# A change to a kernel

A Trainium2 kernel in raw Bass. Each change is traced through the code before it is run; then its result is given, and at the end why.

## The inputs

The reference program's inputs, by name, type and shape:

~~~text
x: float32 [4, 1024, 256]
ctx_1024: float32 [4, 154, 256]
mask_BxSxS2_if1: int32 [4, 1024, 154]
L0_attn_Wd_q_w: float32 [256, 128]
L0_attn_Wd_q_b: float32 [128]
L0_attn_Wu_q_w: float32 [128, 256]
L0_attn_Wu_q_b: float32 [256]
L0_attn_Wq_r_w: float32 [128, 256]
L0_attn_Wq_r_b: float32 [256]
L0_attn_Wk_r_w: float32 [256, 256]
L0_attn_Wk_r_b: float32 [256]
L0_attn_Wd_kv_w: float32 [256, 128]
L0_attn_Wd_kv_b: float32 [128]
L0_attn_Wu_k_w: float32 [128, 256]
L0_attn_Wu_k_b: float32 [256]
L0_attn_Wu_v_w: float32 [128, 256]
L0_attn_Wu_v_b: float32 [256]
L0_attn_Wo_w: float32 [256, 256]
L0_attn_Wo_b: float32 [256]
L0_xattn_W0: float32 [256, 256]
L0_xattn_b0: float32 [256]
L0_xattn_W1: float32 [256, 256]
L0_xattn_b1: float32 [256]
L0_xattn_W2: float32 [256, 256]
L0_xattn_b2: float32 [256]
L0_xattn_W3: float32 [256, 256]
L0_xattn_b3: float32 [256]
L0_ffn_choice_w: float32 [8, 256]
L0_ffn_w1: float32 [8, 256, 512]
L0_ffn_w2: float32 [8, 512, 256]
~~~

## The kernel

This version passes the check below. Parts that the changes do not touch are left out, as marked.

~~~python
from contextlib import ExitStack
import numpy as np
import concourse.bass as bass
from concourse import mybir
F32 = mybir.dt.float32
BF16 = mybir.dt.bfloat16
I32 = mybir.dt.int32
U32 = mybir.dt.uint32
ALU = mybir.AluOpType
ACT = mybir.ActivationFunctionType
AX = mybir.AxisListType
P = 128
B, S, D = 4, 1024, 256
H = 16
HD = D // H
SK = 154
SKR = SK - P
T = S // P
C = D // P
N = 512
HALVES = S // N
LAT = 128
E, F = 8, 512
CAP = S * 2 // E
EPS = 1e-5
TERMS = [(0, 0), (0, 1), (0, 2), (1, 0), (1, 1), (2, 0)]
KQ = HD * len(TERMS)
KM = KQ + 3
# ... lines 29 to 31 left out
G = 2
TILES = G * HALVES
NG = H // G
V32 = 32
# ... lines 36 to 57 left out
class Place:
    def __init__(self, plan, b=0):
        self.plan, self.b, self.nth, self.waited = plan, b, plan.nth, {}
    def made(self, upto):
        before = 0 if self.plan is FIRST else self.b * len(EACH.items) + len(FRONT)
        return before + (upto + START)
    def taken(self, engine, upto):
        ahead = 10 ** 6
        before = (0 if self.plan is FIRST
                  else self.b * EACH.taken(engine, ahead) + FIRST.taken(engine, ahead))
        return before + (self.plan.taken(engine, upto) + START)
# ... lines 69 to 72 left out
                   else ("kx", 0) if i == 8 else ("qx", i - 9))
        return self.nth(name, n)
PIECES = 13
RING = 4
PIECES_OF = [len(range(i, PIECES, RING)) for i in range(RING)]
# ... lines 78 to 98 stand in the diff
    had = {}
    for n, (what, unit) in enumerate(order):
        if what == "st":
            if n > last_max and len(free) == 2:
                free = [0, 1, 2] + free
# ... lines 104 to 108 left out
TURN_SELF, TURN_CROSS = 3, 4
START = 2
COPIED = 16
BITS = 30
AT_ONCE = 2
TRIES = 2 ** AT_ONCE - 1
# ... lines 115 to 127 stand in the diff
def decoder_block(nc, a, out):
    ctx = ExitStack()
    with ctx:
        def sb(name, shape, dt=F32):
            return ctx.enter_context(nc.sbuf_tensor(name, shape, dt))
# ... lines 133 to 136 left out
        PS = ctx.enter_context(nc.psum_tensor("banks", [P, 8, N], F32))
        q_parts = dram("q_parts", (3, D, S), BF16)
        k_parts = dram("k_parts", (3, D, S), BF16)
        kx_parts = dram("kx_parts", (P, 3, C, SK), BF16)
        x2_rows = dram("x2_rows", (B * S, D), F32)
        acc_rows = dram("acc_rows", (B * S, D), F32)
        ident = sb("ident", [P, P])
        identb = sb("identb", [P, P], BF16)
# ... lines 145 to 147 left out
        cosT = sb("cosT", [P, S])
        sinT = sb("sinT", [P, S])
# ... lines 150 to 165 left out
        oT = sb("oT", [P, NG, N])
        early = oT[:, :, :].rearrange("p g n -> p (g n)")
        mask_i = early[:, 0:T * SK].bitcast(I32).rearrange("p (t k) -> p t k", k=SK)
        xT = sb("xT", [P, C, S])
        cxT = sb("cxT", [P, C, SK])
        maskb = sb("maskb", [P, T, 160], BF16)
        pT = sb("pT", [P, 4, N])
        ctkv = sb("ctkv", [P, S])
        z = sb("z", [P, T, D])
        iota_f = z[:, 0, :]
        full = sb("full", [P, 2, N])
        rest = sb("rest", [P, 2, N])
        part = sb("part", [P, RING, 3, N], BF16)
        qst = sb("qst", [P, H, S], BF16)
        kst = sb("kst", [P, H, S], BF16)
        kxst = sb("kxst", [P, H, 160], BF16)
        V = sb("V", [P, T, H, V32])
        Vx = sb("Vx", [P, H, V32])
        Vr = sb("Vr", [P, NG, V32])
        mh = sb("mh", [P, 2, T, G, HALVES])
        nmf = sb("nmf", [P, T, G])
        nmr = sb("nmr", [P, T, G])
        nmp = sb("nmp", [P, 2, T, 3 * G], BF16)
        nmT = sb("nmT", [3 * G, 2, S], BF16)
# ... lines 190 to 203 left out
        by_cos = room_k[:, 2 * T * D:2 * T * D + C * N].rearrange("p (c n) -> p c n", c=C)
        by_sin = room_k[:, 2 * T * D + C * N:2 * T * D + 2 * C * N].rearrange("p (c n) -> p c n", c=C)
        cx = room_k[:, 3 * T * D:3 * T * D + 2 * D].rearrange("p (t d) -> p t d", d=D)
        ctq = room_k[:, 3 * T * D + 2 * D:3 * T * D + 2 * D + S]
        q_room = qst[:, :, :].rearrange("p h n -> p (h n)").bitcast(F32)
        k_room = kst[:, :, :].rearrange("p h n -> p (h n)").bitcast(F32)
        v_room = V[:, :, :, :].rearrange("p t h n -> p (t h n)")
# ... lines 211 to 299 left out
        s_nm = sem("minus_max_ready")
        s_nt = sem("minus_max_turned")
        s_ne = sem("minus_max_rows_ready")
        s_nl = [sem(f"minus_max_loaded{i}") for i in range(2)]
# ... lines 304 to 323 left out
        from_one = [s_xb, s_item, s_mask, s_p2, s_evd, s_eva, s_x2, s_nt, s_ne, s_gt, s_y, s_si, s_te, s_ye,
                    s_pk, s_pe2] + s_pw + s_nl
        @blk.sync
        def _(sp):
            for semaphore in from_one:
                sp.sem_inc(semaphore, START)
            def load_x(b):
                if not isinstance(b, int):
                    wait_apart(sp, s_pu, (b - 1) * ST_ALL + ST_SELF)
                sp.dma_start(x[:, :, :], ROWS_P(a["x"][bass.ds(b * S, S), :])).then_inc(s_x, 16)
                sp.dma_start(cx[:, 0, :], a["ctx"][bass.ds(b * SK, P), :]).then_inc(s_x, 16)
                sp.dma_start(cx[0:SKR, 1, :], a["ctx"][bass.ds(b * SK + P, SKR), :]).then_inc(s_x, 16)
            def load_residual(b):
                sp.dma_start(xb[:, :, :], ROWS_P(a["x"][bass.ds(b * S, S), :])).then_inc(s_xl, 16)
            def load_mask(b):
                sp.dma_start(mask_i[:, :, :], a["mask"][bass.ds(b * S, S), :].rearrange("(t p) d -> p t d", p=P)
# ... lines 340 to 352 left out
            ):
                for dst, src in loads:
                    sp.dma_start(dst, src).then_inc(semaphore, 16)
            load_mask(0)
            load_residual(0)
            def store_piece(b, i, dst, cols):
                sp.wait_ge(s_p4, b * PIECES + i + 1)
                for k in range(3):
                    sp.dma_start(dst[k], part[:, i % RING, k, 0:cols]).then_inc(s_pw[i % RING], 16)
            def stored(b, i):
                wait_apart(sp, *[w for r in range(RING) for w in (
                    s_pw[r], 48 * (b * PIECES_OF[r] + len(range(r, i + 1, RING))) + START)])
            def rows_of(parts, c, half):
                rows = parts.rearrange("k (h c d) n -> k c h d n", c=C, d=HD // C)
                return [rows[k, c, :, :, half * N:(half + 1) * N] for k in range(3)]
            def load_stack(dst, parts, mc, which, s):
# ... lines 369 to 379 stand in the diff
            def load_q(b):
                stored(b, 3)
                load_stack(qst, q_parts, 0, 0, s_ql[0])
            def store_keys(b):
# ... lines 384 to 387 left out
                sp.dma_start(kst[KQ:KM, :, :].rearrange("p h (a n) -> p (h a) n", n=P),
                             onesb[0:KM - KQ, :].rearrange("p (a n) -> p a n", a=1).to_broadcast(
                                 [KM - KQ, H * T, P])).then_inc(s_on, 16)
                load_stack(qst, q_parts, 1, 0, s_ql[1])
                store_piece(b, 8, [kx_parts[:, k, :, :].rearrange("p c n -> p (c n)") for k in range(3)], C * SK)
                stored(b, 8)
                for c in range(C):
                    for t, term in enumerate(TERMS):
# ... lines 396 to 403 stand in the diff
                wait_apart(sp, s_ql[0], b * 192 + 96, s_ql[1], b * 192 + 96)
                for i in range(9, 13):
                    mc, half = (i - 9) // 2, (i - 9) % 2
                    store_piece(b, i, [q_parts[k, mc * P:(mc + 1) * P, half * N:(half + 1) * N]
                                       for k in range(3)], N)
                    if i % 2 == 0:
# ... lines 410 to 416 stand in the diff
                    load_mask(b + 1)
                    wait_apart(sp, s_ql[0], b * 192 + 192, s_ql[1], b * 192 + 192, s_kl[0], b * 96 + 96,
                               s_kl[1], b * 96 + 96, s_kx, b * 192 + 192)
                    store_front(b + 1, range(6))
                    load_q(b + 1)
                    store_keys(b + 1)
                    wait_apart(sp, s_evd, at.taken("D", at.nth("yx", 3) + 1))
                    load_residual(b + 1)
                wait_apart(sp, s_ln, (b * 2 + 2) * T)
                sp.dma_start(ROWS_P(x2_rows[bass.ds(b * S, S), :]), z[:, :, :]).then_inc(s_x2, 16)
# ... lines 427 to 432 left out
            with sp.Fori(0, B - 1) as b:
                rest_of_batch(b, True)
            rest_of_batch(B - 1, False)
            sp.wait_ge(s_pu, B * ST_ALL)
            def load_expert(e, i):
                sp.dma_start(we1[i], a["w1"][bass.ds(e, 1), :, :].rearrange("a (c p) f -> p (a c) f", p=P)
                             ).then_inc(s_we[i], 16)
                sp.dma_start(we2[i], a["w2"][bass.ds(e, 1), :, :].rearrange("a (c p) d -> p (a c) d", p=P)
# ... lines 441 to 443 left out
            with sp.Fori(0, E // 2 - 1) as i:
                for half in range(2):
                    wait_apart(sp, s_y, i * UNITS + B * (half + 1) + START)
                    load_expert(i * 2 + 2 + half, half)
            def load_sum(b):
                sp.wait_ge(s_sc[b], E * 32 + COPIED)
                sp.dma_start(fin[b][:, :, :], ROWS_P(acc_rows[b * S:(b + 1) * S, :])).then_inc(s_al[b], 16)
            for b in range(B - 1):
                load_sum(b)
            for b in range(B):
                if b == 1:
                    load_sum(B - 1)
                for half, done in enumerate((s_fv, s_fl)):
                    tiles = slice(half * T // 2, (half + 1) * T // 2)
                    sp.wait_ge(done, b + 1)
                    sp.dma_start(ROWS_P(out[b * S:(b + 1) * S, :])[:, tiles, :],
                                 fin[b][:, tiles, :]).then_inc(s_out, 16)
            sp.wait_ge(s_out, 2 * B * 16)
            sp.wait_ge(s_x2, B * 16 + START)
        @blk.gpsimd
        def _(pool):
            steps = [0]
            def link(ins):
                steps[0] += 1
                ins.then_inc(s_pool, 1)
                pool.wait_ge(s_pool, steps[0])
            link(pool.memset(ident[:, :], 0.0))
            link(pool.affine_select(out=ident[:, :], in_=ident[:, :], compare_op=ALU.not_equal, fill=1.0,
                                    base=0, pattern=[[-1, P]], channel_multiplier=1))
            link(pool.memset(tri[:, :], 0.0))
            link(pool.affine_select(out=tri[:, :], in_=tri[:, :], compare_op=ALU.is_ge, fill=1.0,
                                    base=0, pattern=[[-1, P]], channel_multiplier=1))
            link(pool.iota(iota_f, pattern=[[1, CAP]], base=0, channel_multiplier=0,
                           allow_small_or_imprecise_dtypes=True))
            link(pool.tensor_copy(iota[:, :], iota_f))
            link(pool.tensor_copy(identb[:, :], ident[:, :]))
            link(pool.memset(onesb[:, :], 1.0))
            link(pool.iota(lane[:, :], pattern=[[0, 1]], base=0, channel_multiplier=1,
                           allow_small_or_imprecise_dtypes=True))
            pool.memset(mhalf[:, :], -0.5).then_inc(s_id, 1)
            for tile in (V[:, :, :, :], Vx[:, :, :], Vr[:, :, :]):
                link(pool.memset(tile, 0.0))
            link(pool.memset(V[:, :, :, HD:HD + 1], 1.0))
            link(pool.memset(Vx[:, :, HD:HD + 1], 1.0))
            link(pool.memset(Vr[:, :, HD:HD + 1], 1.0))
            link(pool.memset(kxst[:, :, :], 1.0))
            link(pool.memset(kxst[0:KQ, :, SK:160], 0.0))
            pool.memset(maskb[:, :, SK:160], MASKED).then_inc(s_ms, 1)
            def split(b, i0, i1):
                for i in range(i0, i1 + 1):
                    if i < i1:
                        p, r, cols = i % 2, i % RING, C * SK if i == 8 else N
# ... lines 496 to 498 left out
                        pool.tensor_tensor(rest[:, p, 0:cols], full[:, p, 0:cols], part[:, r, 0, 0:cols],
                                           ALU.subtract).then_inc(s_p2, 1)
                    if i > i0:
                        i -= 1
                        p, r, cols = i % 2, i % RING, C * SK if i == 8 else N
                        pool.wait_ge(s_p3, b * PIECES + i + 1)
                        pool.tensor_tensor(part[:, r, 2, 0:cols], rest[:, p, 0:cols], part[:, r, 1, 0:cols],
                                           ALU.subtract).then_inc(s_p4, 1)
            def rsqrt(b, n):
                for half in range(2):
                    tiles = slice(half * T // 2, (half + 1) * T // 2)
                    pool.wait_ge(s_z, b * 4 + n * 2 + half + 1)
                    pool.tensor_tensor(rstd[:, tiles], ve[:, tiles], mhalf[:, tiles], ALU.pow).then_inc(s_rs, 1)
# ... lines 512 to 539 left out
            pool.wait_ge(s_x2, B * 16 + START)
            for b in range(B):
                rows = slice(b * S, (b + 1) * S)
                pool.dma_start(acc_rows[rows, :], x2_rows[rows, :]).then_inc(s_sc[b], COPIED)
# ... lines 544 to 557 left out
            def experts(i, last):
                for u in range(UNITS):
# ... lines 560 to 563 left out
                    if more:
                        wait_apart(pool, s_gt, i * UNITS + u + 1 + START)
                        gather(b, 1 - half)
                    wait_apart(pool, s_ye, i * UNITS + u + 1 + START, s_sc[b], (i * 2 + half) * 32 + COPIED)
# ... lines 568 to 577 left out
        def _(act):
            def taken_before(at, idx):
                act.wait_ge(s_item, at.made(idx + 1))
            def copy_item(at, idx, dst, cols=N):
                taken_before(at, idx)
                act.activation(dst, PS[:, at.bank(idx), 0:cols], ACT.Copy).then_inc(s_eva, 1)
            def part1(at, b, i, cols):
                p, r = i % 2, i % RING
                act.wait_ge(s_evd, at.taken("D", at.piece(i) + 1))
                act.wait_ge(s_pw[r], 48 * (b * PIECES_OF[r] + (i // RING)) + START)
                act.activation(part[:, r, 0, 0:cols], full[:, p, 0:cols], ACT.Copy).then_inc(s_p1, 1)
            def part2(b, i, cols):
                p = i % 2
                act.wait_ge(s_p2, b * PIECES + i + 1 + START)
                act.activation(part[:, i % RING, 1, 0:cols], rest[:, p, 0:cols], ACT.Copy).then_inc(s_p3, 1)
            def attention(b, n0, units, scale):
                per = units // NG
                banks = BANKS_CROSS if n0 else BANKS_SELF
                for n in range(units + LAG + 1):
                    if n < units:
                        act.wait_ge(s_st, b * ST_ALL + n0 + n + 1)
                        if n0 + n >= 4:
                            act.wait_ge(s_pu, b * ST_ALL + n0 + n - 3)
                        act.activation(pT[:, n % 4, :], PS[:, banks[n], :], ACT.Exp,
                                       scale=scale).then_inc(s_ex, 1)
                    m = n - LAG - 1
                    if m >= 0 and m % per == per - 1:
                        k = m // per
                        act.wait_ge(s_pu, b * ST_ALL + n0 + m + 1)
                        if n0 == 0 and k == 0:
                            act.wait_ge(s_mask, b + 1 + START)
                        act.activation(oT[:, k, :], PS[:, 5 + k % 2, :],
                                       ACT.Copy).then_inc(s_ave, 1)
            def parts(at, b, i0, i1):
                for i in range(i0, i1 + 1):
                    if i < i1:
                        part1(at, b, i, C * SK if i == 8 else N)
                    if i > i0:
                        part2(b, i - 1, C * SK if i == 9 else N)
            def turned_half(at, name):
                for n in (1, 3):
                    copy_item(at, at.nth(name, n), xT[:, n // 2, (n % 2) * N:(n % 2 + 1) * N])
# ... lines 620 to 622 left out
            def rest_of_batch(b, more):
                at = Place(EACH if more else LAST, b)
                turned_half(at, "oT")
                for half in range(2):
                    copy_item(at, at.nth("x1T", 2 * half + 1), xT[:, 1, half * N:(half + 1) * N])
                parts(at, b, 9, 13)
                attention(b, ST_SELF, ST_CROSS, SCALE_CROSS)
# ... lines 630 to 634 left out
                if more:
                    attention(b + 1, 0, ST_SELF, SCALE_SELF)
            parts(Place(FIRST), 0, 0, 9)
            attention(0, 0, ST_SELF, SCALE_SELF)
# ... lines 639 to 641 left out
            with act.Fori(0, E // 2) as i:
                for u in range(UNITS):
                    k = u % 2
                    act.wait_ge(s_y, i * UNITS + u - 1 + START)
                    for fh in range(2):
                        act.wait_ge(s_h, i * UNITS * 2 + 2 * u + fh + 1)
                        act.activation(hT[k][:, 2 * fh:2 * fh + 2, :].rearrange("p f j -> p (f j)"),
                                       PS[:, 2 + 2 * k + fh, :], ACT.Silu).then_inc(s_si, 1)
            for b in range(B):
                act.wait_ge(s_fb, b + 1)
                for t in range(T // 2, T):
# ... lines 653 to 659 stand in the diff
            chain = {"before": 0, "steps": 0}
            def link(ins, how=wait):
                chain["steps"] += 1
                ins.then_inc(s_dve, 1)
                how(dve, s_dve, chain["before"] + chain["steps"])
            def ready(at, idx):
                dve.wait_ge(s_item, at.made(idx + 1))
            def copy_item(at, idx, dst, cols=N):
                ready(at, idx)
                dve.tensor_copy(dst, PS[:, at.bank(idx), 0:cols]).then_inc(s_evd, 1)
            def full_free(b, i):
                dve.wait_ge(s_p2, b * PIECES + max(0, i - 1) + START)
            def roped(at, b, i):
                half, name, c0 = i % 4 // 2, "qk"[i // 4], (2, 6)[i // 4]
                idx = at.nth(name, 4 * half)
                cols = slice(half * N, (half + 1) * N)
                dve.wait_ge(s_evd, at.taken("D", idx))
                for c in range(C):
                    ready(at, idx + c)
                    dve.scalar_tensor_tensor(out=by_cos[:, c, :], in0=PS[:, at.bank(idx + c), :],
                                             scalar=bcol[:, c0 + 2 + c:c0 + 3 + c], in1=cosT[:, cols],
                                             op0=ALU.add, op1=ALU.mult)
                    dve.scalar_tensor_tensor(out=by_sin[:, c, :], in0=PS[:, at.bank(idx + c), :],
                                             scalar=bcol[:, c0 + 2 + c:c0 + 3 + c], in1=sinT[:, cols],
                                             op0=ALU.add, op1=ALU.mult).then_inc(s_evd, 1)
                dve.wait_ge(s_evd, at.taken("D", idx + 2))
                dve.tensor_tensor(by_cos[:, 0, :], by_cos[:, 0, :], by_sin[:, 1, :], ALU.subtract)
                link(dve.tensor_tensor(by_cos[:, 1, :], by_cos[:, 1, :], by_sin[:, 0, :], ALU.add))
                for c in range(C):
                    full_free(b, i + c)
                    ready(at, idx + 2 + c)
# ... lines 691 to 733 stand in the diff
                        dve.wait_ge(s_xb, b * 2 + 2 + START)
                    else:
                        dve.wait_ge(s_x2, b * 16 + START)
                        dve.wait_ge(s_xb, b * 2 + 1 + START)
                for n in range(n0, n1):
                    idx, (chunk, c) = at.nth(name, n), divmod(n, 4)
                    ready(at, idx)
                    heads = PS[:, at.bank(idx), :].rearrange("p (h a k) -> p a h k", a=HALVES, k=V32)
                    sums = rz[:, n % 2, :].rearrange("p (a h) -> p a h", a=HALVES)
                    link(dve.reciprocal(sums, heads[:, :, :, HD]))
                    for a in range(HALVES):
# ... lines 745 to 749 left out
            def residual_sum(at, name, half, meanwhile=None):
                for k in (2 * half, 2 * half + 1):
# ... lines 752 to 759 left out
                    if meanwhile is not None and k % 2 == 0:
                        meanwhile()
                link(ins, wait_apart)
                for t in range(4 * half, 4 * half + 4):
                    ins = dve.bn_aggr(mv[:, t, :], st6[:, t, :])
                link(ins)
                tiles = slice(4 * half, 4 * half + 4)
                dve.tensor_scalar(ve[:, tiles], mv[:, tiles, 1], EPS, None, ALU.add).then_inc(s_z, 1)
            def normalise(b, n, half):
                dve.wait_ge(s_rs, b * 4 + n * 2 + half + 1)
                for t in range(4 * half, 4 * half + 4):
                    dve.tensor_scalar(z[:, t, :], z[:, t, :], mv[:, t, 0:1], rstd[:, t:t + 1],
                                      ALU.subtract, ALU.mult).then_inc(s_ln, 1)
            def turn_in(at):
                for n in range(4):
                    copy_item(at, at.nth("xT", n), xTf[:, n // 2, (n % 2) * N:(n % 2 + 1) * N])
            def latents(at):
                for name, dst, col in (("ctq", ctq, 0), ("ctkv", ctkv, 1)):
                    for half in range(HALVES):
                        idx = at.nth(name, half)
                        ready(at, idx)
                        dve.tensor_scalar(dst[:, half * N:(half + 1) * N], PS[:, at.bank(idx), :],
                                          bcol[:, col:col + 1], None, ALU.add).then_inc(s_evd, 1)
            def turned_half(at, name):
                for n in (0, 2):
                    copy_item(at, at.nth(name, n), xT[:, n // 2, (n % 2) * N:(n % 2 + 1) * N])
            def turn_ctx(at):
                copy_item(at, at.nth("ctxT"), cxT[:, :, :].rearrange("p c n -> p (c n)"), C * SK)
            def values(at, b):
                for k in range(4):
                    idx = at.nth("v", k)
                    ready(at, idx)
                    for t in range(2):
                        ins = dve.tensor_tensor(
                            V[:, 2 * k + t, :, 0:HD],
# ... lines 795 to 811 left out
                for j in range(TILES):
                    rows = slice(V32 * j, V32 * j + SKR)
                    ins = dve.tensor_tensor(
                        Vr[rows, :, 0:HD],
                        PS[rows, at.bank(idx), 0:D].rearrange("p (g j d) -> p g j d", j=G, d=HD)[:, :, j // HALVES, :],
                        brow[rows, 2, :].rearrange("p (g j d) -> p g j d", j=G, d=HD)[:, :, j // HALVES, :], ALU.add)
                ins.then_inc(s_evd, 1)
            def shift_logits(b):
                wait_apart(dve, s_lo, b + 1)
                lgp = PS[:, 6, 0:T * E].rearrange("p (t e) -> p t e", e=E)
                link(dve.tensor_reduce(lgm[:, :], lgp, AX.X, ALU.max))
                dve.tensor_tensor(lg[:, :, :], lgp,
                                  lgm[:, :].rearrange("p (t e) -> p t e", e=1).to_broadcast([P, T, E]),
                                  ALU.subtract).then_inc(s_ls, 1)
            def softmax_experts(b):
                wait_apart(dve, s_le, b + 1)
                link(dve.tensor_reduce(lgs[:, :], lge[:, :, :], AX.X, ALU.add))
                link(dve.reciprocal(lgm[:, :], lgs[:, :]))
                link(dve.tensor_tensor(prob[:, :, bass.ds(b * E, E)], lge[:, :, :],
                                       lgm[:, :].rearrange("p (t e) -> p t e", e=1).to_broadcast([P, T, E]),
                                       ALU.mult))
            def rest_of_batch(b, more):
                at = Place(EACH if more else LAST, b)
                chain["before"], chain["steps"] = b * DVE_STEPS + FIRST_STEPS, 0
# ... lines 836 to 840 left out
                for half in range(2):
                    copy_item(at, at.nth("x1T", 2 * half), xT[:, 0, half * N:(half + 1) * N])
# ... lines 843 to 846 left out
                    c = (i - 9) // 2
                    dve.tensor_scalar(full[:, i % 2, :], PS[:, at.bank(idx), :], bcol[:, 12 + c:13 + c], None,
                                      ALU.add).then_inc(s_evd, 1)
                if more:
# ... lines 851 to 857 stand in the diff
                heads_out(at, b, "ox", 0, T)
                if more:
                    roped(at, b + 1, 6)
                for n in range(4):
                    copy_item(at, at.nth("oxT", n), xT[:, n // 2, (n % 2) * N:(n % 2 + 1) * N])
# ... lines 863 to 867 left out
                for n in range(4):
                    copy_item(at, at.nth("x2T", n), xT[:, n % 2, (n // 2) * N:(n // 2 + 1) * N])
                if more:
                    attention(b + 1, 0, 0, ORDER_NEXT, False)
# ... lines 872 to 874 left out
                assert chain["steps"] == DVE_STEPS - (0 if more else FIRST_STEPS)
# ... lines 876 to 886 left out
            attention(0, 0, 0, ORDER_SELF, False)
            assert chain["steps"] == FIRST_STEPS
# ... lines 889 to 905 left out
            with dve.Fori(0, TURNS) as n:
# ... lines 907 to 918 left out
                dve.tensor_reduce(thr, cand.rearrange("p j n -> p n j"), AX.X, ALU.max).then_inc(s_r, 1)
# ... lines 920 to 935 left out
            link_r(dve.tensor_tensor(pos[:, :, :], prob[:, :, :], picks[:, :, :, 2], ALU.subtract))
            link_r(dve.tensor_copy(picks[:, :, :, 3], pos[:, :, :]))
            link_r(dve.tensor_tensor(picks[:, :, :, 4], pos[:, :, :], picks[:, :, :, 3], ALU.subtract))
# ... lines 939 to 941 left out
            link_r(dve.tensor_scalar(pos[:, :, :], pos[:, :, :], 1.0, None, ALU.subtract))
            def choose(n, e, b):
                wait_apart(dve, s_pk, n - 1 + START)
# ... lines 945 to 948 left out
            def take_choice(e, half, link):
                wait_apart(dve, s_pk, (e + 1) * B + START)
                dve.tensor_copy(picked[:, :, :, :].rearrange("p b j c -> p (b j c)"),
                                PS[:, 1, 0:B * 2 * COLS]).then_inc(s_pe2, 1)
                dve.wait_ge(s_pe2, e + 1 + START)
# ... lines 954 to 962 left out
            def turned(n, k):
                dve.wait_ge(s_gt, n + 1 + START)
                dve.tensor_copy(xgT[k].rearrange("p c j -> p (c j)"), PS[:, 0, :]).then_inc(s_te, 1)
            def gated(n, e, b, half):
                wait_apart(dve, s_y, n + 1 + START, s_sc[b], e * 32 + COPIED)
# ... lines 968 to 982 left out
            def experts(i, last):
# ... lines 984 to 988 left out
                for u in range(UNITS):
                    half, b = divmod(u, B)
# ... lines 991 to 1012 left out
            def apply_layernorm(b):
# ... lines 1014 to 1016 left out
                for t in range(T // 2):
                    ins = dve.tensor_scalar(fin[b][:, t, :], fin[b][:, t, :], fmv[:, b, t, 0:1],
                                            frstd[:, b, t:t + 1], ALU.subtract, ALU.mult)
# ... lines 1020 to 1031 left out
        def _(pe):
# ... lines 1033 to 1045 left out
            def turn_tokens(at, name, src, per_tile=None):
                for n in range(4):
                    idx = at.nth(name, n)
                    for k in range(4):
                        t = 4 * (n % 2) + k
                        if per_tile is not None and n % 2 == 0:
# ... lines 1052 to 1057 left out
            def turn_normalised(at, b, name, n):
                for k in range(4):
                    half, chunk = divmod(k, 2)
# ... lines 1061 to 1066 left out
                                           ident[:, :])
                    ins.then_inc(s_item, 1)
            def project(at, idx, w, rhs, half, m, cols=N):
                ps = item(at, idx)
                for c in range(C):
# ... lines 1072 to 1087 stand in the diff
                                pe.wait_ge(s_kx, b * 192 + 192)
                            else:
                                pe.wait_ge(s_ql[g * G // 8], b * 192 + 96)
                                pe.wait_ge(s_kl[g * G // 8], b * 96 + 96)
                        if n >= 3:
                            pe.wait_ge(s_smu, b * SM_ALL + n0 + n - 2)
                        ps = PS[:, n % 3, :]
                        if cross:
                            h, t0 = g * G + k // 3, 3 * (k % 3)
                            nt = min(3, T - t0)
                            pe.matmul(ps[:, 0:nt * SK], identb[:, :], maskb[:, t0:t0 + nt, 0:SK],
                                      start=True, stop=False, skip_group_check=True)
                            for t in range(t0, t0 + nt):
                                ins = pe.matmul(ps[:, (t - t0) * SK:(t - t0 + 1) * SK],
# ... lines 1102 to 1135 stand in the diff
                            for t in range(4):
                                pe.matmul(ps[:, t * P:(t + 1) * P], maskb[:, 4 * half + t, 0:P], identb[:, :],
                                          start=(t == 0), stop=False, skip_group_check=True)
                            ins = pe.matmul(ps, kxst[0:KM, head, 0:P], qst[0:KM, head, cols],
                                            start=False, stop=True, skip_group_check=True)
                        else:
                            for j in range(TILES):
                                head, half = g * G + j // HALVES, j % HALVES
                                cols = slice(half * N, (half + 1) * N)
                                rows = PS[V32 * j:V32 * (j + 1), banks[n], :]
                                for t in range(4):
                                    pe.matmul(rows[:, t * P:(t + 1) * P], maskb[:, 4 * half + t, P:P + V32],
                                              identb[:, :], start=(t == 0), stop=False, skip_group_check=True,
                                              tile_position=(0, V32 * j))
                                ins = pe.matmul(rows, kxst[0:KM, head, P:P + V32], qst[0:KM, head, cols],
                                                start=False, stop=True, skip_group_check=True,
                                                tile_position=(0, V32 * j))
                        ins.then_inc(s_st, 1)
                    else:
                        g, k = divmod(n, per)
                        (wait_apart if cross and k == TILES else wait)(pe, s_ex, b * ST_ALL + u0 + n + 1)
                        if k == 0 and g >= 2:
# ... lines 1158 to 1165 stand in the diff
                            ins = pe.matmul(av[V32 * k:V32 * (k + 1), :], Vx[:, g * G + k // HALVES, :], pT[:, n % 4, :],
                                            start=True, stop=False, tile_position=(0, V32 * k),
                                            skip_group_check=True)
                        else:
                            for j in range(TILES):
                                rows = slice(V32 * j, V32 * j + SKR)
                                ins = pe.matmul(av[V32 * j:V32 * (j + 1), :], Vr[rows, g, :], pT[rows, n % 4, :],
                                                start=False, stop=True, skip_group_check=True,
                                                tile_position=(V32 * j, V32 * j))
                        ins.then_inc(s_pu, 1)
            def close_stage(b, cross):
# ... lines 1177 to 1183 stand in the diff
                    ps = item(at, idx)
                    for k in range(4):
                        ins = pe.transpose(ps[:, k * P:(k + 1) * P], oT[:, chunk * 4 + k, c * P:(c + 1) * P],
                                           ident[:, :])
                    ins.then_inc(s_item, 1)
# ... lines 1189 to 1211 left out
            def latents(at):
                taken_upto(at, at.nth("xT", 3) + 1)
                for name, w in (("ctq", wdq), ("ctkv", wdkv)):
                    for half in range(HALVES):
                        project(at, at.nth(name, half), w, xTf, half, 0)
            def operands(at, name, half):
# ... lines 1218 to 1220 left out
                cols = slice(half * N, (half + 1) * N)
                for m in range(C):
                    if name == "k":
                        project(at, idx + m, wkr, xTf, half, m)
                    else:
                        pe.matmul(item(at, idx + m), wqr[:, m * P:(m + 1) * P], latent[:, cols],
                                  start=True, stop=True).then_inc(s_item, 1)
                for m in range(C):
                    pe.matmul(item(at, idx + 2 + m), up[:, m * P:(m + 1) * P], latent[:, cols],
                              start=True, stop=True).then_inc(s_item, 1)
            def values(at):
# ... lines 1232 to 1249 left out
                for j in range(TILES):
                    for c in range(C):
                        ins = pe.matmul(ps[V32 * j:V32 * j + SKR, 0:D], cxT[:, c, P:SK], w2x[:, c, :],
                                        start=(c == 0), stop=(c == C - 1), tile_position=(0, V32 * j),
# ... lines 1254 to 1261 left out
            def self_attention(at, b, order):
                taken_upto(at, len(at.plan.items))
                attention(b, 0, 0, 0, order, False)
                close_stage(b, False)
            def rest_of_batch(b, more):
# ... lines 1267 to 1272 left out
                    if i < 2:
                        taken_upto(at, at.nth("x1T", 2 * i + 1) + 1)
                    project(at, at.nth("qx", i), w0, xT, i % 2, i // 2)
                if more:
                    turn_in(at, b + 1)
# ... lines 1278 to 1284 stand in the diff
                    operands(at, "q", 1)
                    operands(at, "k", 0)
                o_tiles(at, "ox", 0, T)
                if more:
# ... lines 1289 to 1294 left out
                if more:
                    self_attention(at, b + 1, ORDER_NEXT)
# ... lines 1297 to 1307 left out
            for name in "qk":
                for half in range(HALVES):
# ... lines 1310 to 1313 left out
            self_attention(at, 0, ORDER_SELF)
# ... lines 1315 to 1339 left out
            def pick(n, e, b):
                wait_apart(pe, s_oh, n + 1)
                if b == 0:
                    pe.wait_ge(s_pe2, e + START)
# ... lines 1344 to 1350 left out
            def turn_rows(n, e, b):
                pe.wait_ge(s_g[b], e * 32 + 32)
                pe.wait_ge(s_te, n + START)
# ... lines 1354 to 1358 left out
            def hidden(n, turn, u, first_unit=False):
                k, half = u % 2, u // B
                if u % B == 0:
                    pe.wait_ge(s_we[half], turn * 32 + 32)
                pe.wait_ge(s_te, n + 1 + START)
                if not first_unit:
                    pe.wait_ge(s_si, (n - 1) * 2 + START)
# ... lines 1366 to 1372 left out
            def expert_out(i, u):
                k, half = u % 2, u // B
                pe.wait_ge(s_si, i * UNITS * 2 + 2 * u + 2 + START)
                pe.wait_ge(s_ye, i * UNITS + u - 1 + START)
# ... lines 1377 to 1401 left out
def host_arrays(i):
# ... lines 1403 to 1406 left out
    order = np.concatenate([np.arange(0, D, 2), np.arange(1, D, 2)])
# ... lines 1408 to 1440 left out
~~~

## The check

Each version is built for the chip and then run in the instruction-level simulator with its race detector on. The run must end, and the outputs must be finite and agree with the reference within bounds. A version can fail by a data race, a semaphore race, a deadlock, NaN or inf, wrong values, a read of memory that it has not written, or a refusal by the build. The simulator fills memory that was never written with NaN and refuses most reads of bytes that still belong to an earlier tile. The race detector takes semaphore waits and drains, with what follows from them, as order. Queue order serves between TensorE's matmuls and transposes, except in the row-tile case below; on another engine it does not order a compute instruction's write after an earlier compute instruction's read, whatever the distance. It also counts as data races, when nothing orders them, two engines on one PSUM bank and 32-partition quadrant, reads included; two matmuls from different row tiles of one tiling mode into one bank and quadrant; and two Pool instructions in which different Q7 cores both read or both write the same 16 partitions, the cores being counted from each operand's start partition. A wait on an engine's compute instruction covers its earlier compute instructions. Most reads of SBUF or PSUM bytes last written under another tensor's name are refused, padding included.

## Change 1, to the kernel above

~~~diff
--- before.py
+++ after.py
@@ -78,21 +78,22 @@
 SM_SELF, SM_CROSS = H * T * HALVES, H * 3
 ST_SELF, ST_CROSS = NG * HALVES * T * G, NG * (TILES + 1)
 LAG = 2
-def schedule(sm_group, st_group, lead, turn):
+def schedule(groups, sm_all, st_all, lead, turn):
     order, av = [], 0
-    total = NG * st_group + sm_group + lead
+    sm_group, st_group = sm_all // groups, st_all // groups
+    total = st_all + sm_group + lead
     for k in range(total):
-        if k < NG * sm_group:
+        if k < sm_all:
             order.append(("smax", k))
-        if k >= sm_group + turn and (k - turn) % sm_group == 0 and (k - turn) // sm_group <= NG:
+        if k >= sm_group + turn and (k - turn) % sm_group == 0 and (k - turn) // sm_group <= groups:
             order.append(("turn", (k - turn) // sm_group - 1))
         st = k - sm_group - lead
         if st >= 0:
             order.append(("st", st))
-        if av <= st - LAG - (k >= NG * sm_group):
+        if av <= st - LAG - (k >= sm_all):
             order.append(("av", av))
             av += 1
-    return order + [("av", n) for n in range(av, NG * st_group)]
+    return order + [("av", n) for n in range(av, st_all)]
 def score_banks(order):
     last_max = max(n for n, (what, _) in enumerate(order) if what == "smax")
     banks, before, free = [], [], [3, 4]
@@ -115,13 +116,15 @@
 TURNS = BITS // AT_ONCE
 COLS = 5
 UNITS = 2 * B
-ORDER_SELF = schedule(SM_SELF // NG, ST_SELF // NG, 12, TURN_SELF)
+TURNS_SELF, TURNS_CROSS = NG * HALVES, NG
+TURNS_ALL = TURNS_SELF + TURNS_CROSS
+ORDER_SELF = schedule(TURNS_SELF, SM_SELF, ST_SELF, 12, TURN_SELF)
 ORDER_NEXT = []
 for step in ORDER_SELF:
     ORDER_NEXT.append(step)
     if step[0] == "smax" and step[1] % 3 == 2 and step[1] < 3 * T:
         ORDER_NEXT.append(("logits", step[1] // 3))
-ORDER_CROSS = schedule(SM_CROSS // NG, ST_CROSS // NG, 18, TURN_CROSS)
+ORDER_CROSS = schedule(TURNS_CROSS, SM_CROSS, ST_CROSS, 18, TURN_CROSS)
 BANKS_SELF, BEFORE_SELF = score_banks(ORDER_SELF)
 BANKS_CROSS, BEFORE_CROSS = score_banks(ORDER_CROSS)
 SM_ALL, ST_ALL = SM_SELF + SM_CROSS, ST_SELF + ST_CROSS
@@ -369,11 +372,11 @@
                 for t, term in enumerate(TERMS):
                     src = parts[term[which], mc * P:(mc + 1) * P, :].rearrange("(h d) n -> d h n", d=HD)
                     sp.dma_start(dst[t * HD:(t + 1) * HD, mc * 8:(mc + 1) * 8, :], src).then_inc(s, 16)
-            def load_minus_max(b, n, g):
-                sp.wait_ge(s_ne, b * 2 * NG + n + 1 + START)
+            def load_minus_max(b, n, g, cols):
+                sp.wait_ge(s_ne, b * TURNS_ALL + n + 1 + START)
                 for p in range(3):
-                    sp.dma_start(qst[KQ + p:KQ + p + 1, g * G:(g + 1) * G, :],
-                                 nmT[p * G:(p + 1) * G, n % 2, :]).then_inc(s_nl[n % 2], 16)
+                    sp.dma_start(qst[KQ + p:KQ + p + 1, g * G:(g + 1) * G, cols],
+                                 nmT[p * G:(p + 1) * G, n % 2, 0:cols.stop - cols.start]).then_inc(s_nl[n % 2], 16)
             def store_front(b, pieces):
                 for i in pieces:
                     store_piece(b, i, rows_of(q_parts if i < 4 else k_parts, i % 2, i % 4 // 2), N)
@@ -396,8 +399,9 @@
                         src = kx_parts[:, term[1], c, :].rearrange("(h d) n -> d h n", d=HD)
                         sp.dma_start(kxst[t * HD:(t + 1) * HD, c * 8:(c + 1) * 8, 0:SK], src).then_inc(s_kx, 16)
             def self_attention(b):
-                for g in range(NG):
-                    load_minus_max(b, g, g)
+                for m in range(TURNS_SELF):
+                    half = m % HALVES
+                    load_minus_max(b, m, m // HALVES, slice(half * N, (half + 1) * N))
             def rest_of_batch(b, more):
                 if more:
                     load_x(b + 1)
@@ -410,7 +414,7 @@
                         stored(b, i)
                         load_stack(qst, q_parts, mc, 0, s_ql[mc])
                 for g in range(NG):
-                    load_minus_max(b, NG + g, g)
+                    load_minus_max(b, TURNS_SELF + g, g, slice(0, S))
                 if more:
                     at = Place(EACH, b)
                     wait_apart(sp, s_item, at.made(at.nth("ox", T - 1) + 1))
@@ -653,7 +657,7 @@
                     ins = act.activation(fin[b][:, t, :], fin[b][:, t, :], ACT.Identity,
                                          bias=fshift[:, b, t:t + 1], scale=frstd[:, b, t:t + 1])
                 ins.then_inc(s_fl, 1)
-        FIRST_STEPS = 4 + NG * 4
+        FIRST_STEPS = 4 + TURNS_SELF * 4
         DVE_STEPS = FIRST_STEPS + NG * 3 + 2 * (T + 4) + 4
         @blk.vector
         def _(dve):
@@ -691,43 +695,48 @@
                     dve.scalar_tensor_tensor(out=full[:, c, :], in0=PS[:, at.bank(idx + 2 + c), :],
                                              scalar=bcol[:, c0 + c:c0 + c + 1], in1=by_cos[:, c, :],
                                              op0=ALU.add, op1=ALU.add).then_inc(s_evd, 1)
-            def attention(b, n0, g0, order, cross):
-                sm_group = (SM_CROSS if cross else SM_SELF) // NG
+            def attention(b, n0, m0, order, cross):
+                sm_group = SM_CROSS // TURNS_CROSS if cross else SM_SELF // TURNS_SELF
                 for what, n in order:
                     if what == "logits" and n == T - 1:
                         shift_logits(b - 1)
                     if what == "smax":
-                        if order is ORDER_NEXT and n == sm_group - 1:
+                        if order is ORDER_NEXT and n == 3 * T + 3:
                             softmax_experts(b - 1)
                         dve.wait_ge(s_sm, b * SM_ALL + n0 + n + 1)
-                        g, k = divmod(n, sm_group)
+                        m, k = divmod(n, sm_group)
+                        tiles = slice(0, T)
                         if cross:
                             j, t0, nt = k // 3, 3 * (k % 3), min(3, T - 3 * (k % 3))
                             dve.tensor_reduce(nmf[:, t0:t0 + nt, j:j + 1],
                                               PS[:, n % 3, 0:nt * SK].rearrange("p (t k) -> p t k", k=SK),
                                               AX.X, ALU.max, negate=True).then_inc(s_smu, 1)
                         else:
-                            j, t, half = k // (T * HALVES), k // HALVES % T, k % HALVES
+                            tiles = slice(m % 2 * T // 2, (m % 2 + 1) * T // 2)
+                            j, t, half = k // T, tiles.start + k // 2 % 4, k % 2
                             dve.tensor_reduce(mh[:, 0, t, j, half:half + 1], PS[:, n % 3, :],
                                               AX.X, ALU.max).then_inc(s_smu, 1)
                         if k == sm_group - 1:
-                            p = (g0 + g) % 2
+                            m += m0
+                            p = m % 2
                             dve.wait_ge(s_smu, b * SM_ALL + n0 + n + 1)
                             if not cross:
-                                link(dve.tensor_reduce(nmf[:, :, :], mh[:, 0, :, :, :], AX.X, ALU.max,
-                                                          negate=True))
-                            dve.wait_ge(s_nt, b * 2 * NG + max(0, g0 + g - 1) + START)
-                            link(dve.tensor_copy(nmp[:, p, :, 0:G], nmf[:, :, :]))
-                            link(dve.tensor_tensor(nmr[:, :, :], nmf[:, :, :], nmp[:, p, :, 0:G],
-                                                      ALU.subtract))
-                            link(dve.tensor_copy(nmp[:, p, :, G:2 * G], nmr[:, :, :]))
-                            dve.tensor_tensor(nmp[:, p, :, 2 * G:3 * G], nmr[:, :, :], nmp[:, p, :, G:2 * G],
-                                              ALU.subtract).then_inc(s_nm, 1)
+                                link(dve.tensor_reduce(nmf[:, tiles, :], mh[:, 0, tiles, :, :], AX.X, ALU.max,
+                                                       negate=True))
+                            dve.wait_ge(s_nt, b * TURNS_ALL + max(0, m - 1) + START)
+                            link(dve.tensor_copy(nmp[:, p, tiles, 0:G], nmf[:, tiles, :]))
+                            link(dve.tensor_tensor(nmr[:, tiles, :], nmf[:, tiles, :], nmp[:, p, tiles, 0:G],
+                                                   ALU.subtract))
+                            link(dve.tensor_copy(nmp[:, p, tiles, G:2 * G], nmr[:, tiles, :]))
+                            dve.tensor_tensor(nmp[:, p, tiles, 2 * G:3 * G], nmr[:, tiles, :],
+                                              nmp[:, p, tiles, G:2 * G], ALU.subtract).then_inc(s_nm, 1)
                     elif what == "turn":
-                        dve.wait_ge(s_nt, b * 2 * NG + g0 + n + 1 + START)
-                        m = g0 + n
-                        dve.wait_ge(s_nl[m % 2], 48 * (b * NG + m // 2) + START)
-                        dve.tensor_copy(nmT[:, m % 2, :], PS[0:3 * G, 7, :].bitcast(BF16)).then_inc(s_ne, 1)
+                        m = m0 + n
+                        dve.wait_ge(s_nt, b * TURNS_ALL + m + 1 + START)
+                        dve.wait_ge(s_nl[m % 2], 48 * (b * (TURNS_ALL // 2) + m // 2) + START)
+                        cols = S if cross else N
+                        dve.tensor_copy(nmT[:, m % 2, 0:cols],
+                                        PS[0:3 * G, 7, :].bitcast(BF16)[:, 0:cols]).then_inc(s_ne, 1)
             def heads_out(at, b, name, n0, n1):
                 if n0 == 0:
                     if name == "ox":
@@ -851,7 +860,7 @@
                     turn_in(at)
                     turn_ctx(at)
                     latents(at)
-                attention(b, SM_SELF, NG, ORDER_CROSS, True)
+                attention(b, SM_SELF, TURNS_SELF, ORDER_CROSS, True)
                 if more:
                     for i in (0, 2, 4):
                         roped(at, b + 1, i)
@@ -1072,16 +1081,17 @@
                     ins = pe.matmul(ps[:, 0:cols], w[:, c, m * P:(m + 1) * P], rhs[:, c, half * N:half * N + cols],
                                     start=(c == 0), stop=(c == C - 1))
                 ins.then_inc(s_item, 1)
-            def attention(b, n0, u0, g0, order, cross):
-                sm_group = (SM_CROSS if cross else SM_SELF) // NG
+            def attention(b, n0, u0, m0, order, cross):
+                sm_group = SM_CROSS // TURNS_CROSS if cross else SM_SELF // TURNS_SELF
                 per = (ST_CROSS if cross else ST_SELF) // NG
                 banks, before = (BANKS_CROSS, BEFORE_CROSS) if cross else (BANKS_SELF, BEFORE_SELF)
                 for what, n in order:
                     if what == "logits":
                         logits(n, b - 1)
                     elif what == "smax":
-                        g, k = divmod(n, sm_group)
-                        if k == 0 and g * G % 8 == 0:
+                        m, k = divmod(n, sm_group)
+                        g = m if cross else m // HALVES
+                        if k == 0 and (cross or m % 2 == 0) and g * G % 8 == 0:
                             if cross:
                                 pe.wait_ge(s_mask, b + 1 + START)
                                 pe.wait_ge(s_ql[g * G // 8], b * 192 + 192)
@@ -1102,34 +1112,38 @@
                                                 qst[0:KQ, h, t * P:(t + 1) * P], kxst[0:KQ, h, 0:SK],
                                                 start=False, stop=(t == t0 + nt - 1), skip_group_check=True)
                         else:
-                            h, t, half = g * G + k // (T * HALVES), k // HALVES % T, k % HALVES
+                            h, t, half = g * G + k // T, m % 2 * 4 + k // 2 % 4, k % 2
                             ins = pe.matmul(ps, qst[0:KQ, h, t * P:(t + 1) * P],
                                             kst[0:KQ, h, half * N:(half + 1) * N], start=True, stop=True)
                         ins.then_inc(s_sm, 1)
                     elif what == "turn":
-                        m = g0 + n
-                        pe.wait_ge(s_nm, b * 2 * NG + m + 1)
-                        pe.wait_ge(s_ne, b * 2 * NG + m + START)
+                        m = m0 + n
+                        pe.wait_ge(s_nm, b * TURNS_ALL + m + 1)
+                        pe.wait_ge(s_ne, b * TURNS_ALL + m + START)
                         rows = PS[0:3 * G, 7, :].bitcast(BF16)
-                        for t in range(T):
-                            ins = pe.transpose(rows[:, t * P:(t + 1) * P], nmp[:, m % 2, t, :], identb[:, :])
+                        for t in range(T if cross else T // 2):
+                            tile = t if cross else t + m % 2 * 4
+                            ins = pe.transpose(rows[:, t * P:(t + 1) * P], nmp[:, m % 2, tile, :], identb[:, :])
                         ins.then_inc(s_nt, 1)
                     elif what == "st":
                         g, k = divmod(n, per)
-                        head, half = g * G + k % TILES // HALVES, k % HALVES
+                        if cross:
+                            head, half, new = g * G + k % TILES // HALVES, k % HALVES, k == 0
+                        else:
+                            half, kc, head = k // (T * G), k // G % T, g * G + k % G
+                            new = k % (T * G) == 0
                         cols = slice(half * N, (half + 1) * N)
-                        if k == 0:
-                            if not cross and g == 0:
+                        if new:
+                            if n == 0 and not cross:
                                 pe.wait_ge(s_on, b * 16 + 16)
-                            m = g0 + g
-                            pe.wait_ge(s_nl[m % 2], 48 * (b * NG + m // 2 + 1) + START)
+                            m = m0 + (g if cross else g * 2 + half)
+                            pe.wait_ge(s_nl[m % 2], 48 * (b * (TURNS_ALL // 2) + m // 2 + 1) + START)
                         if before[n] is not None:
                             pe.wait_ge(s_ex, b * ST_ALL + u0 + before[n] + 1)
                         elif banks[n] < 3:
                             pe.wait_ge(s_smu, b * SM_ALL + n0 + (SM_CROSS if cross else SM_SELF))
                         ps = PS[:, banks[n], :]
                         if not cross:
-                            kc = k // TILES
                             ins = pe.matmul(ps, kst[0:KM, head, kc * P:(kc + 1) * P],
                                             qst[0:KM, head, cols], start=True, stop=True)
                         elif k < TILES:
@@ -1158,8 +1172,9 @@
                             pe.wait_ge(s_ave, b * 2 * NG + (NG if cross else 0) + g - 1)
                         av = PS[:, 5 + g % 2, :]
                         if not cross:
-                            kc, j = divmod(k, TILES)
-                            ins = pe.matmul(av[V32 * j:V32 * (j + 1), :], V[:, kc, g * G + j // HALVES, :], pT[:, n % 4, :],
+                            half, kc, head = k // (T * G), k // G % T, g * G + k % G
+                            j = k % G * HALVES + half
+                            ins = pe.matmul(av[V32 * j:V32 * (j + 1), :], V[:, kc, head, :], pT[:, n % 4, :],
                                             start=(kc == 0), stop=(kc == T - 1), tile_position=(0, V32 * j),
                                             skip_group_check=True)
                         elif k < TILES:
@@ -1177,7 +1192,7 @@
                 pe.wait_ge(s_smu, b * SM_ALL + (SM_ALL if cross else SM_SELF))
                 pe.wait_ge(s_ex, b * ST_ALL + (ST_ALL if cross else ST_SELF))
                 pe.wait_ge(s_ave, b * 2 * NG + (2 if cross else 1) * NG)
-                pe.wait_ge(s_ne, b * 2 * NG + (2 if cross else 1) * NG + START)
+                pe.wait_ge(s_ne, b * TURNS_ALL + (TURNS_ALL if cross else TURNS_SELF) + START)
             def o_tiles(at, name, n0, n1):
                 for n in range(n0, n1):
                     idx, (chunk, c) = at.nth(name, n), divmod(n, 4)
@@ -1278,7 +1293,7 @@
                     turn_ctx(at)
                     latents(at)
                 taken_upto(at, at.nth("ctkv" if more else "qx", -1) + 1)
-                attention(b, SM_SELF, ST_SELF, NG, ORDER_CROSS, True)
+                attention(b, SM_SELF, ST_SELF, TURNS_SELF, ORDER_CROSS, True)
                 close_stage(b, True)
                 if more:
                     operands(at, "q", 0)
~~~

### Trace

1. The hunks in order.
- `schedule`: takes group count and totals instead of per-group sizes.
- Constants: `TURNS_SELF`=16, `TURNS_CROSS`=8, `TURNS_ALL`=24; both orders are rebuilt.
- SP `load_minus_max`: column slice of `qst` rows KQ.. and `nmT`; `s_ne`, `s_nl` counts.
- SP loops: 16 self loads, then cross loads from n=16.
- `FIRST_STEPS`: `s_dve` count.
- DVE `attention`: `mh`, `nmf`, `nmr`, `nmp`, `nmT`, bank 7, `softmax_experts` moved to n=27.
- DVE cross call: m0=16.
- PE `attention`: smax, turn, st, av indices; banks 0-7; `s_nm`, `s_ne`, `s_nt`, `s_nl`.
- `close_stage`, and the PE cross call.

2. Schedule. SM_SELF=256 and ST_SELF=256, so both self groups are 16. `total` = 256+16+12 = 284. smax n is at k=n. Turn m needs (k-3)%16==0 from k=19, so it stands at k=16m+19; the last is turn 15 at k=259, inside 284. st n is at k=n+28, so the st that needs turn m (n=16m) stands at k=16m+28, nine trips after it. av n follows st n+2 (n+3 once k>=256), and the return adds the tail. Cross: 48/8=6, 40/8=5, total 40+6+18=64, as before. Closed.

3. Smax indices. PE: `h, t, half = g * G + k // T, m % 2 * 4 + k // 2 % 4, k % 2`, g=m//2. DVE: `j, t, half = k // T, tiles.start + k // 2 % 4, k % 2`, with `tiles` 0:4 or 4:8. For m=0, k=0..7 is head 0, tiles 0-3; k=8..15 is head 1. For m=31//2=15: g=7, tiles 4-7, k=15 gives head 15, tile 7, half 1. The two sides agree, and (m=2g, 2g+1) covers eight tiles of two heads. The guard `k == 0 and (cross or m % 2 == 0) and g * G % 8 == 0` fires at m=0 and m=8, waiting `s_ql[0]`, then `s_ql[1]`, before those heads are read.

4. Splitting the maxima. Group m reads `mh[:, 0, tiles, :, :]` ([P,4,2,2], reduced over X to [P,4,2]) into `nmf[:, tiles, :]`; shapes agree. The wait `s_smu >= ...n+1` covers the sixteen writes. Could the next group overwrite `nmr` while the last unlinked subtract still reads it? Group m+1 first runs a linked reduce and a linked copy; those waits on DVE instructions cover the earlier subtract. `nmf` readers and `mh` readers are linked themselves. In the cross part `nmf` is rewritten only after the linked copy and subtract. Closed.

5. `nmp` slot p=m%2. DVE waits `s_nt >= b*24 + max(0, m-1) + START`, which is turns 0..m-2 done. Turn m-2 is the last PE reader of slot p: m=15 needs 14 turns counted... max(0,14)=14 turns are 0..13, and turn 13 is m-2. At cross m=16 the count is 15, turns 0..14, and turn 14 read slot 0. Cross fills all eight tiles. At b+1, m=0 the base 24(b+1) covers all 24 previous turns. PE waits `s_nm >= b*24+m+1`. Ordered both ways.

6. Turn data and bank 7. Self: four transposes of `nmp[:, m % 2, tile, :]`, tile = t + m%2*4, into bf16 columns 0:512 of bank 7; DVE copies `[:, 0:cols]` with cols=N. Only written columns are read. The output runs are unit step, even and aligned, which the Trainium skill's PSUM page asks of a 2-byte transpose. Bank 7 exclusion: PE waits `s_ne >= b*24+m+START`, meaning turn m-1 was copied; DVE waits `s_nt >= b*24+m+1+START`. `close_stage` waits 16 or 24 copies. No overlap.

7. `nmT` and loads. Twenty-four loads a batch, twelve per parity, each 3*16=48. DVE before copying turn m: `s_nl[m % 2] >= 48 * (b * 12 + m // 2) + START`; m=0: 12b earlier loads; m=2: one more; m=16: eight more. That is load m-2 complete, so slot m%2 is free and no two loads of one parity overlap. SP waits `s_ne >= b*24+n+1+START`. Destination `qst[96+p, 2g:2g+2, cols]` is 1x2x512, source 2 partitions x 512: equal sizes, contiguous last dimensions, no partition step outside dim 0. The half m%2 matches tiles 4*(m%2)...

8. St. per=32: `half, kc, head = k // 16, k // 2 % 8, g*2 + k % 2`. `new` at k=0 and 16 waits load m=2g+half by `48 * (b * 12 + m // 2 + 1) + START`. For g=7, k=16: m=15, parity 1, eight loads. Each matmul reads only `cols` of its half, so the unloaded half is not touched. Cross: m=16+g, m//2+1=9 for m=16, that is eight self loads of that parity plus one. `s_on` is waited at n=0. Cross loads overwrite both halves; they follow `s_ne` of turn 16, DVE's `s_nt` wait, and the PE transpose, which covers all earlier self st matmuls. Closed.

9. Av. `j = k % G * HALVES + half`: head index j//2, half j%2, as the untouched last st branch (`j // HALVES`, `j % HALVES`) reads them. The quadrant 32j gets `start=(kc == 0)` and stop at kc=7. Does the later start in half 1 erase half 0? The PSUM page of the Trainium skill limits the cleared bits to the quadrants written; half 1 uses j=1,3 while half 0 used j=0,2. The row tile is 0 with all 128 rows, so no row-tile conflict. `V[:, kc, head, :]` and `pT[:, n % 4, :]` use the same n as st. ACT reads the bank after the group's 32nd av, still at m%32==31.

10. Bank rotation. The switch condition in `score_banks` still sees st after the last smax at k=255 (st 227). Its remaining lines are left out. PE still waits all maxima before the first use of a bank below 3, and `before` otherwise.

11. Progress. At k=16m+19, PE's smax needs `s_smu` for n-2=16m+17, so DVE has passed the end of group m at 16m+15 and `s_nm` will come. DVE's turn m waits for a PE transpose earlier in PE order than anything dependent on it. PE's st 16m waits for SP, whose load waits only on that copy. PE st n waits at most for exp n-2; ACT exp n-2 needs av n-6, and av n-3 is already issued. No cycle.

12. Logits. `ORDER_NEXT` inserts logits 7 after smax 23; softmax is at `n == 3 * T + 3` = 27, formerly 31. Does the earlier st start (k=28) block it? DVE does shift_logits at k=23, fed by PE logits already issued; the ACT lines that answer are left out, but stand before its `attention(b + 1, ...)`. St 2 at k=30 needs exp 0, which follows. Bank 6: first av of g=1 is n=32 at k=62; by then PE has waited `s_smu` near n=60, covering DVE's reads of bank 6. Ordered.

13. Step counts. A self turn has four links, 16*4+4=68 = FIRST_STEPS (four roped links). DVE_STEPS = 68+24+24+4 = 120; cross gives 8*3. The softmax move changes no count, so both assertions hold.

14. Forecast. No fault stands out. The riskiest new access is the st matmul of one half reading `qst` rows 96-98 while the other half is being loaded; it is closed by the `new` wait on `s_nl[m % 2]` and by `cols`. The left-out lines are the remaining doubt. A pass is expected.

Verdict before the run: it passes the check (chance of passing: 90 in 100).

### Result

The version passed the check.

## Why change 1 passed

A near version deadlocked:

~~~text
DeadlockException: Deadlock detected!
simulate(): machine quiescent with 10 timeline(s) still parked — deadlock:
  Core 0: DVE waits for ACT, ACT waits for DVE.
  The program has branches, so an instruction said to be still to come may never run.
  Core 0: DVE is stuck at I-6211 (TensorReduce, kernel.py:837): logits_exp (Sem179) is 0 and must be >= 1. ACT I-2712 (Activation, kernel.py:626) would add 1, but ACT is stuck at it; 1 more instruction would add to it.
[cut]
~~~

From that version to this one:

~~~diff
--- before.py
+++ after.py
@@ -702,5 +702,5 @@
                         shift_logits(b - 1)
                     if what == "smax":
-                        if order is ORDER_NEXT and n == sm_group - 1:
+                        if order is ORDER_NEXT and n == 3 * T + 3:
                             softmax_experts(b - 1)
                         dve.wait_ge(s_sm, b * SM_ALL + n0 + n + 1)
~~~

The easiest place to break was the deferred expert softmax in the next batch's self-attention. `ORDER_NEXT` inserts a logits step after each smax step with `step[1] % 3 == 2` below `3 * T`, so logits 7 follows smax 23, and there DVE runs `shift_logits(b - 1)`, which increments `s_ls`. `softmax_experts` waits on `s_le`, and the two runs show that it must come later in DVE's order.

The old test `n == sm_group - 1` meant 31 when a group held 32 maxima; that protected the earlier kernel. The change makes the group 16, so the same text means 15, ahead of smax 23. `n == 3 * T + 3` is 27 and keeps the order.

The near version differs only in that test. Its message shows DVE stuck at a TensorReduce on `logits_exp`, 0 where 1 is needed, and ACT stuck at the Activation that would add it: each waits for the other. The TensorReduce is likely the first one in `softmax_experts(0)`, and ACT likely waits for the shifted logits; ACT's lines are left out. The deciding rule comes from code and message: DVE cannot reach the step ACT needs while it waits for ACT.

On a chip. No chip run of this version is shown, and a pass in the simulator leaves that open.

The trace in hindsight. The forecast was right. Step 12 decided it: logits 7 after smax 23, softmax at 27, formerly 31. It did not say that the old test would now give 15.

Step 11 is false in "av n-3 is already issued" as a general statement. From k=256 the schedule holds `av` to st-3, so from st 229 on the last one issued before st n is av n-4. The exp needs at most av n-6, so the conclusion stands. The same step's "At k=16m+19, PE's smax needs" fails for m=15: k=259 lies after the last smax, at k=255. There `s_nm` still comes, because PE has already issued every smax and DVE's wait on `s_nt` asks only for turns up to 13.

Steps 10 and 12 rested partly on left-out lines of `score_banks` and of ACT, and step 13 on left-out links. The pass settles those doubts for the simulator: no deadlock, and the step-count assertions hold.

To carry over. When a change shrinks a group size, look for step positions written in terms of that size that really mark a point after another event; here the wait for the exponentials had to stay after the last logits step on the same engine.
